# Normalised convolution, softmax attention and expert layers over a batch of images

A Trainium2 kernel in raw Bass, and a series of changes to it. Each change is traced through the code, then its result is given.

The attention phase runs four stages (`normalize`, `prepare`, `attend`, `norms`) on up to four consecutive images at once, and a rolled `Fori` covers the steady state. `timeline` gives every step a place, and `walk` emits the steps in sorted order on the tensor, scalar, vector and GPSIMD engines, so the order of the steps in each of these queues follows from the places. The tensor engine writes scores to three PSUM banks, row maxima and projections to two, and the convolution, the norm statistics of `normalize` and `prepare`, and the values of an image to the bank `x0`. The scalar engine takes exponentials and logarithms, while the vector and GPSIMD engines do elementwise work and reductions. Hand-written semaphores whose targets come from `im.count` or `place.m` order the engines; the expert phase then reads the stored results from DRAM.

## The inputs

The reference program's inputs, by name, type and shape:

~~~text
x: float32 [32, 64, 56, 56]
L0_conv_weight: float32 [64, 64, 3, 3]
L1_attn_W_q: float32 [64, 32]
L1_attn_W_k: float32 [64, 32]
L1_attn_W_v: float32 [64, 32]
L1_attn_W_o: float32 [32, 64]
L1_attn_b_o: float32 [64]
L1_ffn_Wr: float32 [64, 8]
L1_ffn_br: float32 [8]
L1_ffn_W1: float32 [8, 64, 64]
L1_ffn_b1: float32 [8, 64]
L1_ffn_g1: float32 [8, 64]
L1_ffn_be1: float32 [8, 64]
L1_ffn_m1: float32 [8, 64]
L1_ffn_v1: float32 [8, 64]
L1_ffn_W2: float32 [8, 64, 64]
L1_ffn_b2: float32 [8, 64]
L1_ffn_g2: float32 [8, 64]
L1_ffn_be2: float32 [8, 64]
L1_ffn_m2: float32 [8, 64]
L1_ffn_v2: float32 [8, 64]
L1_ffn_Wo: float32 [8, 64, 64]
L1_ffn_bo: float32 [8, 64]
~~~

## The kernel

This version passes the check below. Parts that the changes do not touch are left out, as marked.

~~~python
import numpy as np
import concourse.bass as bass
from concourse import mybir
from contextlib import ExitStack
F32, F32R = mybir.dt.float32, mybir.dt.float32r
ALU, ACT, AX = mybir.AluOpType, mybir.ActivationFunctionType, mybir.AxisListType
P = 128
C = 64
HW = 56
PAIRS = HW // 2
HALF = PAIRS * HW
S = 2 * HALF
U = 32
HID, EXP = 64, 8
EP = EXP // 2
CH = 4
CW = HALF // CH
CP = PAIRS // CH
QC = 8
QW = HALF // QC
KB = -(-S // P)
SP = KB * P
MC = 7
MW = S // MC
KS = 3 * U
MR = 4
NMR = -(-KB // MR)
AHEAD = 5
PADW = HW + 2
RB = -(-HALF // P)
RW = RB * P
SCALE = 1.0 / float(np.sqrt(U))
N_M0 = 4 * CH + AHEAD * MR * MC + AHEAD
N_M = 4 * CH + KB * MC + NMR
STEPS = KB + 1
SLOT = QC * STEPS
DVE_LAG = 0.3
VALUE_AFTER = 3.1
PIECE_STEP = 3
NORM_STEP = 2.5
PROJ_STEP = 2
PROJECT_AT = 4
DIVIDE_STEP = 1.4
CONV_AT, NORMS_AT, STATS_AT = 3, 10, 85
def timeline(lag):
    order = []
    for c in range(QC):
        for k in range(0, KB, 2):
            order.append((c * STEPS + k, "attend", "score", (c, k)))
            if k + 1 < KB:
                order.append((c * STEPS + k + 1, "attend", "score", (c, k + 1)))
            order.append((c * STEPS + k + VALUE_AFTER, "attend", "value", (c, k)))
        end, stage = ((c + 1) * STEPS, "attend") if c + 1 < QC else (0, "norms")
        order.append((end + 1.5, stage, "gather", (c,)))
        order.append((end + PROJECT_AT + lag, stage, "project", (c,)))
        order += [(end + PROJECT_AT + 1 + DIVIDE_STEP * n + lag, stage, "divide", (c, n)) for n in range(4)]
    at = NORMS_AT
    for kind, q in (("mean", 0), ("mean", 1), ("var", 0), ("mean", 2), ("var", 1), ("mean", 3), ("var", 2), ("var", 3)):
        order.append((at + lag, "norms", kind, (q,)))
        if kind == "var":
            order.append((at + 5 + lag, "norms", "hi", (q,)))
        at += NORM_STEP
    order += [(STATS_AT + 2.5 * m, "normalize", "stats", (m,)) for m in range(MC)]
    at = STATS_AT + 2.5 * MC
    order += [(at + 1, "normalize", "moments", ()), (at + 5 + lag, "normalize", "pair", ()), (at + 8 + lag, "normalize", "shift", ())]
    order += [(at + 12 + 4 * r + lag, "normalize", "pad", (r,)) for r in range(CH)]
    at = CONV_AT
    for kind, q in (("conv", 0), ("mean", 0), ("conv", 1), ("var", 0), ("mean", 1), ("conv", 2), ("var", 1), ("mean", 2),
                    ("conv", 3), ("var", 2), ("mean", 3), ("var", 3)):
        order.append((at + lag, "prepare", kind, (q,)))
        if kind == "var":
            order += [(at + 7 + PROJ_STEP * n, "prepare", "proj", (q, n)) for n in range(4)]
        at += PIECE_STEP
    order += [(at + 5 + 3 * n + lag, "prepare", "values", (n,)) for n in range(2)]
    border = at + 12
    ahead = AHEAD * MR
    for b in range(KB):
        start, blocks, places, stage = (border, ahead, SLOT - 6 - border, "prepare") if b < ahead else (0.5, KB - ahead, border - 6, "attend")
        for m in range(MC):
            place = start + (b % ahead * MC + m) * places / (blocks * MC)
            order.append((place, stage, "max", (b, m)))
        if b % MR == MR - 1 or b == KB - 1:
            order.append((place + 1.3, stage, "blockmax", (b // MR,)))
            order.append((place + 2.6, stage, "negate", (b // MR,)))
            order.append((place + 4.2, stage, "row", (b // MR,)))
    return sorted(order, key=lambda entry: entry[0])
def rows_needed(c):
    return -(-(c + 1) * 2 * QW // (P * MR))
class Place:
    def __init__(self, slot, use, after):
        self.slot, self.use, self.after = slot, use, after
    def m(self, n):
        return n if self.slot is None else self.slot.count(N_M, N_M0 + n)
    def bank(self):
        return (self.use + (0 if self.slot is None else self.slot.c * N_M + N_M0)) % 2
class Image:
    def __init__(self, c, t=None):
        self.c, self.t, self.parity = c, t, c % 2
    def count(self, per, n):
        return self.c * per + n if self.t is None else self.t * (2 * per) + (self.c * per + n)
    def number(self):
        return self.c if self.t is None else self.t * 2 + self.c
def wait(engine, semaphore, value):
    if not isinstance(value, int) or value > 0:
        engine.wait_ge(semaphore, value)
def wait_apart(engine, semaphore, value, passed):
    wait(engine, semaphore, value)
    engine.sem_inc(passed, 1)
ACT_LAG = 0.8
def walk(engine, images, lag, step):
    order = timeline(lag)
    def slot(normalize, prepare, attend, norms):
        stages = {"normalize": normalize, "prepare": prepare, "attend": attend, "norms": norms}
        uses, after = {}, {}
        for _, stage, kind, args in order:
            if stages[stage] is not None:
                if kind in ("proj", "max", "row"):
                    uses[kind, args] = len(uses)
                elif kind == "blockmax":
                    after[kind, args] = uses["max", (min(args[0] * MR + MR, KB) - 1, MC - 1)] + 1
                elif kind == "score" and args[1] == 0:
                    needed = rows_needed(args[0]) - 1
                    after[kind, args] = 0 if needed < AHEAD else uses["row", (needed,)] + 1
        at = attend if attend is not None else norms
        for _, stage, kind, args in order:
            if stages[stage] is not None:
                place = Place(None if attend is None and norms is None else at, uses.get((kind, args)), after.get((kind, args)))
                step(stage, kind, stages[stage], place, *args)
    slot(Image(0), None, None, None)
    slot(Image(1), Image(0), None, None)
    slot(Image(2), Image(1), Image(0), None)
    loops = (images - 4) // 2
    with engine.Fori(0, loops) as t:
        for j in range(2):
            slot(Image(j + 3, t), Image(j + 2, t), Image(j + 1, t), Image(j, t))
    slot(Image(images - 1), Image(images - 2), Image(images - 3), Image(images - 4))
    slot(None, Image(images - 1), Image(images - 2), Image(images - 3))
    slot(None, None, Image(images - 1), Image(images - 2))
    slot(None, None, None, Image(images - 1))
def attention_phase(nc, images, x, conv_w, w_q, w_k, w_v, w_o, b_o, ident_in, block_in, pair_in, t2_dram, hi_dram, lo_dram, ident, feat):
# ... lines 141 to 143 left out
    with ctx:
        def sb(name, shape, dt=F32):
            return ctx.enter_context(nc.sbuf_tensor(name, shape, dt))
        def sem(name):
            return ctx.enter_context(nc.semaphore(name))
# ... lines 149 to 155 left out
        wq_st, wk_st = sb("wq_st", [P, 4, U]), sb("wk_st", [P, 4, U])
        wv_st = sb("wv_st", [P, U])
        wo_st, den_st = sb("wo_st", [P, C]), sb("den_st", [P, C])
        bo_col = sb("bo_col", [P, 1])
        xin = sb("xin", [P, S])
        xpk = sb("xpk", [P, HALF])
        pad = sb("pad", [P, HW + 2, PADW], F32R)
        stats, mv, mv2 = sb("stats", [P, MC, 6]), sb("mv", [P, 2]), sb("mv2", [P, 2])
        gm, gsq, gvar, gln, gs, gb = (sb(n, [P, 2]) for n in ("gm", "gsq", "gvar", "gln", "gs", "gb"))
        tres, xn = sb("tres", [P, HALF]), sb("xn", [P, HALF])
        sq, rstd = sb("sq", [P, 2, CW]), sb("rstd", [P, 2, CW])
        base = sb("base", [P, 2, HALF])
        qs = [sb(f"qs{j}", [P, SP], F32R) for j in range(2)]
        ks = [sb(f"ks{j}", [P, SP], F32R) for j in range(2)]
        vs = [sb(f"vs{j}", [P, KB, C]) for j in range(2)]
        part_max, block_max = sb("part_max", [P, KB, MC]), sb("block_max", [P, NMR * MR])
        neg_max = sb("neg_max", [P, KS + NMR * MR], F32R)
        probs = sb("probs", [P, 4, 2 * QW])
        osb = sb("osb", [P, 2, 2 * QW])
        rden, onorm = sb("rden", [P, QW]), sb("onorm", [P, QW])
        t2 = sb("t2", [P, 2, HALF])
        xn2 = sb("xn2", [P, HALF])
        sq2, rstd2 = sb("sq2", [P, 2, CW]), sb("rstd2", [P, 2, CW])
        hi, lo = sb("hi", [P, HALF], F32R), sb("lo", [P, HALF], F32R)
        pb = [ctx.enter_context(nc.psum_tensor(f"bank{j}", [P, 512], F32)) for j in range(8)]
        s_bank, o_bank, m_bank, x0, x1 = pb[0:3], pb[3], pb[4:6], pb[6], pb[7]
        conv_loaded, loaded_w, weights_ready, setup = sem("conv_loaded"), sem("loaded_w"), sem("weights_ready"), sem("setup")
        signs_ready, conv_turned, fills_done = sem("signs_ready"), sem("conv_turned"), sem("fills_done")
        x_loaded, xpk_loaded = sem("x_loaded"), sem("xpk_loaded")
        dve_chain, pool_chain, dve_passed, pool_passed = sem("dve_chain"), sem("pool_chain"), sem("dve_passed"), sem("pool_passed")
        moments_ready, pair_done, gvar_ready, gln_ready, gs_ready, gb_ready = (
            sem(n) for n in ("moments_ready", "pair_done", "gvar_ready", "gln_ready", "gs_ready", "gb_ready"))
        pad_hi, pad_lo = sem("pad_hi"), sem("pad_lo")
        conv_done, tres_ready, mean_done, cent_ready, sq_ready, var_done, rln_ready, rstd_ready, xn_ready, base_ready = (
            sem(n) for n in ("conv_done", "tres_ready", "mean_done", "cent_ready", "sq_ready", "var_done", "rln_ready", "rstd_ready", "xn_ready", "base_ready"))
        m_done, part_hi, m_used = sem("m_done"), sem("part_hi"), sem("m_used")
        v_done, v_ready = sem("v_done"), sem("v_ready")
        negmax_ready, row_done, row_ready = sem("negmax_ready"), sem("row_done"), sem("row_ready")
        s_done, p_ready, o_done, o_saved, proj_done, t2_ready = (sem(n) for n in ("s_done", "p_ready", "o_done", "o_saved", "proj_done", "t2_ready"))
        mean2_done, cent2_ready, sq2_ready, var2_done, rln2_ready, rstd2_ready, xn2_ready, feat_ready, hi_ready, lo_ready = (
            sem(n) for n in ("mean2_done", "cent2_ready", "sq2_ready", "var2_done", "rln2_ready", "rstd2_ready", "xn2_ready", "feat_ready", "hi_ready", "lo_ready"))
        t2_stored, hi_stored, lo_stored = sem("t2_stored"), sem("hi_stored"), sem("lo_stored")
        def proj_cols(tile, part, q, n):
            if n < 2:
                return tile[part, 0:S].rearrange("p (c a i) -> p c a i", a=2, i=QW)[:, q * CW // QW:(q + 1) * CW // QW, n, :]
            return tile[part, (n - 2) * HALF + q * CW:(n - 2) * HALF + (q + 1) * CW]
        def piece(tile, q):
            return tile[:, q * CW:(q + 1) * CW]
        with nc.Block() as block1:
            @block1.sync
            def _(sp):
                def load(dst, src):
                    sp.dma_start(dst, src).then_inc(loaded_w, 16)
                sp.dma_start(conv_raw[:], conv_w.rearrange("o i a b -> o i (a b)")).then_inc(conv_loaded, 16)
                load(ident[:], ident_in)
                load(block[:], block_in)
                load(pair[:], pair_in)
                for h in range(2):
                    rows = slice(h * C, (h + 1) * C)
                    for r in range(4):
                        load(wq_st[rows, r, :], w_q)
                        load(wk_st[rows, r, :], w_k)
                    load(wv_st[rows, :], w_v)
                    load(bo_col[rows, :], b_o.rearrange("(c a) -> c a", a=1))
                sp.wait_ge(fills_done, 1)
                load(wo_st[0:U, :], w_o)
# ... lines 222 to 234 left out
                def store(image):
                    n, par = image.number(), image.parity
                    def to(dram):
                        return dram[bass.ds(n, 1)].rearrange("i a c n -> (i a c) n")
                    sp.wait_ge(t2_ready, image.count(4 * QC, 4 * QC))
                    sp.dma_start(to(t2_dram), t2[:, par, :]).then_inc(t2_stored, 16)
                    sp.wait_ge(hi_ready, image.count(CH, CH))
                    sp.dma_start(to(hi_dram), hi[:].bitcast(F32)).then_inc(hi_stored, 16)
                    sp.wait_ge(lo_ready, image.count(CH, CH))
                    sp.dma_start(to(lo_dram), lo[:].bitcast(F32)).then_inc(lo_stored, 16)
                fetch(Image(0))
                fetch(Image(1))
# ... lines 247 to 261 left out
            def _(gp):
# ... lines 263 to 278 left out
                def step(stage, kind, im, place, *a):
# ... lines 280 to 289 left out
                    elif (stage, kind) == ("prepare", "var"):
                        q, = a
                        gp.wait_ge(rstd_ready, im.count(CH, q + 1))
                        gp.tensor_tensor(piece(xn, q), piece(xn, q), rstd[:, q % 2, :], ALU.mult).then_inc(xn_ready, 1)
                        gp.wait_ge(xn_ready, im.count(CH, q + 1))
                        gp.tensor_tensor(piece(base[:, im.parity, :], q), piece(tres, q), piece(xn, q), ALU.add).then_inc(base_ready, 1)
                    elif (stage, kind) == ("norms", "var"):
                        q, = a
# ... lines 298 to 307 left out
            def _(dve):
# ... lines 309 to 331 left out
                def step(stage, kind, im, place, *a):
# ... lines 333 to 337 left out
                    elif kind == "blockmax":
                        r, = a
                        blocks = slice(r * MR, min((r + 1) * MR, KB))
                        dve.wait_ge(m_used, place.m(place.after))
                        v.tensor_reduce(block_max[:, blocks], part_max[:, blocks, :], AX.X, ALU.max).then_inc(negmax_ready, 1)
                    elif kind == "negate":
                        r, = a
                        blocks = slice(r * MR, min((r + 1) * MR, KB))
                        dve.wait_ge(negmax_ready, im.count(2 * NMR, 2 * r + 1))
                        v.tensor_scalar(neg_max[:, KS + blocks.start:KS + blocks.stop], block_max[:, blocks], -1.0, None, ALU.mult).then_inc(negmax_ready, 1)
                    elif kind == "row":
                        r, = a
                        n0, n1 = r * MR * P, min((r + 1) * MR * P, S)
                        dve.wait_ge(m_done, place.m(place.use + 1))
                        v.tensor_copy(qs[par][KS:KS + 1, n0:n1], m_bank[place.bank()][KS:KS + 1, 0:n1 - n0]).then_inc(m_used, 1)
                    elif stage == "normalize":
                        if kind == "stats":
# ... lines 355 to 364 left out
                        elif kind == "pair":
                            dve.wait_ge(pair_done, im.count(1, 1))
                            v.tensor_copy(gm[:], x0[:, 0:2]).then_inc(dve_chain, 1)
                            dve.wait_ge(dve_chain, im.count(MC + 4, 2 + MC + 2))
                            v.tensor_tensor(gsq[:, 0:1], gm[:, 0:1], gm[:, 0:1], ALU.mult).then_inc(dve_chain, 1)
# ... lines 370 to 376 left out
                    elif stage == "prepare":
                        if kind == "conv":
                            q, = a
                            if q == 0:
                                dve.wait_ge(xpk_loaded, im.count(32, 32))
                            dve.wait_ge(conv_done, im.count(CH, q + 1))
                            v.tensor_tensor(piece(tres, q), x0[:, 0:CW], piece(xpk, q), ALU.add).then_inc(tres_ready, 1)
                        elif kind == "mean":
                            q, = a
                            dve.wait_ge(mean_done, im.count(CH, q + 1))
                            v.tensor_tensor(piece(xn, q), piece(tres, q), x0[:, 0:CW], ALU.subtract).then_inc(cent_ready, 1)
                        elif kind == "proj":
                            q, n = a
                            which = (qs, ks)[n // 2][par]
                            part = slice(U, 2 * U) if n < 2 else slice(2 * U, 3 * U)
                            dst, src = proj_cols(which, part, q, n), m_bank[place.bank()][part, 0:CW]
                            if n < 2:
                                src = src.rearrange("p (c i) -> p c i", i=QW)
                            dve.wait_ge(part_hi, im.count(4 * CH, 4 * q + n + 1))
                            v.tensor_tensor(dst, src, dst.bitcast(F32), ALU.subtract).then_inc(m_used, 1)
                    elif kind == "project":
                        c, = a
                        dve.wait_ge(proj_done, im.count(QC, c + 1))
                        if c == 0 and im.c:
                            wait(dve, t2_stored, im.count(16, -16))
                    elif kind == "divide":
                        c, n = a
                        cols = slice(c * QW, (c + 1) * QW)
                        if n < 2:
                            half = slice(n * QW // 2, (n + 1) * QW // 2)
                            v.reciprocal(rden[:, half], x1[:, QW + half.start:QW + half.stop]).then_inc(t2_ready, 1)
                            return
                        dve.wait_ge(t2_ready, im.count(4 * QC, 4 * c + n))
                        if n == 2:
                            v.tensor_tensor(onorm[:], x1[:, 0:QW], rden[:], ALU.mult).then_inc(t2_ready, 1)
                        else:
                            v.scalar_tensor_tensor(t2[:, par, cols], onorm[:], bo_col[:, 0:1], base[:, par, cols], ALU.add, ALU.add).then_inc(t2_ready, 1)
                    elif stage == "norms" and kind == "mean":
                        q, = a
                        if q == 0:
                            wait(dve, lo_ready, im.count(CH, 0))
                        dve.wait_ge(mean2_done, im.count(CH, q + 1))
                        v.tensor_tensor(piece(xn2, q), piece(t2[:, par, :], q), x1[:, 0:CW], ALU.subtract).then_inc(cent2_ready, 1)
                walk(dve, images, DVE_LAG, step)
            @block1.scalar
            def _(act):
# ... lines 423 to 425 left out
                def step(stage, kind, im, place, *a):
                    par = im.parity
                    if stage == "normalize":
                        if kind == "pair":
# ... lines 430 to 433 left out
                        elif kind == "pad":
                            r, = a
                            if r == 0:
                                act.wait_ge(gb_ready, im.count(1, 1))
                                wait(act, conv_done, im.count(CH, 0))
                            rows = slice(1 + r * HW // CH, 1 + (r + 1) * HW // CH)
                            cols = slice(r * S // CH, (r + 1) * S // CH)
                            s.activation(pad[:, rows, 1:1 + HW], xin[:, cols].rearrange("c (h w) -> c h w", w=HW), ACT.Identity,
                                         bias=gb[:, 0:1], scale=gs[:, 0:1]).then_inc(pad_hi, 1)
                    elif stage == "prepare":
                        if kind == "mean":
                            q, = a
                            act.wait_ge(cent_ready, im.count(CH, q + 1))
                            s.activation(sq[:, q % 2, :], piece(xn, q), ACT.Square).then_inc(sq_ready, 1)
                        elif kind == "var":
                            q, = a
                            act.wait_ge(var_done, im.count(CH, q + 1))
                            s.activation(rstd[:, q % 2, :], x0[:, 0:CW], ACT.Ln, bias=eps5[:]).then_inc(rln_ready, 1)
                            act.wait_ge(rln_ready, im.count(CH, q + 1))
                            s.activation(rstd[:, q % 2, :], rstd[:, q % 2, :], ACT.Exp, scale=-0.5).then_inc(rstd_ready, 1)
                        elif kind == "proj":
                            q, n = a
                            src = m_bank[place.bank()][0:KS, 0:CW]
                            if n < 2:
                                src = src.rearrange("p (c i) -> p c i", i=QW)
                            act.wait_ge(m_done, place.m(place.use + 1))
                            s.activation(proj_cols((qs, ks)[n // 2][par], slice(0, KS), q, n), src, ACT.Copy).then_inc(part_hi, 1)
                        elif kind == "values":
                            n, = a
                            act.wait_ge(v_done, im.count(2, n + 1))
                            b0, b1 = (0, 13) if n == 0 else (13, KB - 1)
                            last = s.activation(vs[par][:, b0:b1, 0:U], x0[:, 0:(b1 - b0) * U].rearrange("p (b u) -> p b u", u=U), ACT.Copy)
                            if n == 1:
                                last = s.activation(vs[par][0:S - b1 * P, b1, 0:U], x0[0:S - b1 * P, (b1 - b0) * U:(b1 - b0 + 1) * U], ACT.Copy)
                            last.then_inc(v_ready, 1)
                    elif kind == "score":
                        c, k = a
                        n = c * KB + k
                        act.wait_ge(s_done, im.count(QC * KB, n + 1))
                        s.activation(probs[:, n % 4, :], s_bank[n % 3][:, 0:2 * QW], ACT.Exp, scale=SCALE).then_inc(p_ready, 1)
                    elif kind == "gather":
                        c, = a
                        act.wait_ge(o_done, im.count(QC, c + 1))
                        s.activation(osb[:, c % 2, :], o_bank[:, 0:2 * QW], ACT.Copy).then_inc(o_saved, 1)
                    elif stage == "norms" and kind != "divide":
                        q, = a
                        if kind == "mean":
                            act.wait_ge(cent2_ready, im.count(CH, q + 1))
                            s.activation(sq2[:, q % 2, :], piece(xn2, q), ACT.Square).then_inc(sq2_ready, 1)
                        elif kind == "var":
                            act.wait_ge(var2_done, im.count(CH, q + 1))
                            s.activation(rstd2[:, q % 2, :], x1[:, 0:CW], ACT.Ln, bias=eps5[:]).then_inc(rln2_ready, 1)
                            act.wait_ge(rln2_ready, im.count(CH, q + 1))
                            s.activation(rstd2[:, q % 2, :], rstd2[:, q % 2, :], ACT.Exp, scale=-0.5).then_inc(rstd2_ready, 1)
                        elif kind == "hi":
                            act.wait_ge(xn2_ready, im.count(CH, q + 1))
                            if q == 0:
                                wait(act, hi_stored, im.count(16, 0))
                            s.activation(piece(hi, q), piece(xn2, q), ACT.Copy).then_inc(hi_ready, 1)
                walk(act, images, ACT_LAG, step)
            @block1.tensor
            def _(pe):
                mm = nc.tensor.matmul
                pe.wait_ge(loaded_w, 16 * (3 + 2 * 10 + 2))
                pe.wait_ge(signs_ready, 1)
                for tap in range(9):
                    if tap >= 2:
                        pe.wait_ge(weights_ready, tap - 1)
                    mm(m_bank[tap % 2][:, 0:C], conv_sign[:, tap, :, :].rearrange("o h i -> o (h i)"), ident[0:C, 0:C], start=True, stop=True).then_inc(conv_turned, 1)
                pe.wait_ge(weights_ready, 9)
                pe.wait_ge(setup, 1)
                def step(stage, kind, im, place, *a):
                    par = im.parity
                    if kind == "max":
# ... lines 508 to 510 left out
                        wait(pe, m_used, place.m(place.use - 1))
                        mm(m_bank[place.bank()][:, 0:MW], qs[par][0:KS, b * P:(b + 1) * P], ks[par][0:KS, m * MW:(m + 1) * MW], start=True, stop=True).then_inc(m_done, 1)
                    elif kind == "row":
                        r, = a
# ... lines 515 to 519 left out
                    elif kind == "score":
# ... lines 521 to 523 left out
                        if k % 2 and k >= 3:
                            pe.wait_ge(p_ready, im.count(QC * KB, c * KB + k - 2))
                        mm(s_bank[(c * KB + k) % 3][:, 0:2 * QW], ks[par][0:KS + 1, k * P:(k + 1) * P], qs[par][0:KS + 1, c * 2 * QW:(c + 1) * 2 * QW],
                           start=True, stop=True).then_inc(s_done, 1)
                    elif kind == "value":
                        c, k = a
                        if k == 0:
                            wait(pe, o_saved, im.count(QC, c))
                        pe.wait_ge(p_ready, im.count(QC * KB, c * KB + min(k + 2, KB)))
                        for h in range(2):
                            half = slice(h * C, (h + 1) * C)
# ... lines 535 to 551 left out
                    elif stage == "norms" and kind != "divide":
                        q, = a
                        if kind == "mean":
# ... lines 555 to 558 left out
                            else:
                                pe.wait_ge(rln2_ready, im.count(CH, q - 1))
                            mm(x1[:, 0:CW], block[:], piece(t2[:, par, :], q), start=True, stop=True).then_inc(mean2_done, 1)
                        elif kind == "var":
                            if q < 3:
# ... lines 564 to 566 left out
                            pe.wait_ge(sq2_ready, im.count(CH, q + 1))
                            mm(x1[:, 0:CW], block[:], sq2[:, q % 2, :], start=True, stop=True).then_inc(var2_done, 1)
                    elif kind == "pair":
                        pe.wait_ge(moments_ready, im.count(1, 1))
                        wait(pe, v_ready, im.count(2, 0))
                        mm(x0[:, 0:2], pair[:], mv2[:], start=True, stop=True).then_inc(pair_done, 1)
                    elif kind == "conv":
                        q, = a
                        pe.wait_ge(pad_lo, im.count(CH, min(q + 2, CH)))
                        if q == 0:
                            pe.wait_ge(gvar_ready, im.count(1, 1))
                        else:
                            pe.wait_ge(cent_ready, im.count(CH, q))
                        for r in range(4):
                            for dx in range(3):
                                top = 2 * CP * q + r
                                last = mm(x0[:, 0:CW].rearrange("p (r w) -> p r w", w=HW), conv_st[:, r, dx, :],
                                          pad[:, top:top + 2 * CP - 1:2, dx:dx + HW], start=r + dx == 0, stop=r + dx == 5)
                        last.then_inc(conv_done, 1)
                    elif kind == "mean":
                        q, = a
                        pe.wait_ge(tres_ready, im.count(CH, q + 1))
                        if q:
                            pe.wait_ge(rln_ready, im.count(CH, q))
                        mm(x0[:, 0:CW], block[:], piece(tres, q), start=True, stop=True).then_inc(mean_done, 1)
                    elif kind == "var":
                        q, = a
                        if q < 3:
                            pe.wait_ge(tres_ready, im.count(CH, q + 2))
                        else:
                            pe.wait_ge(cent_ready, im.count(CH, CH))
                        pe.wait_ge(sq_ready, im.count(CH, q + 1))
                        mm(x0[:, 0:CW], block[:], sq[:, q % 2, :], start=True, stop=True).then_inc(var_done, 1)
                    elif kind == "proj":
                        q, n = a
                        if n == 0:
                            pe.wait_ge(xn_ready, im.count(CH, q + 1))
                        wait(pe, m_used, place.m(place.use - 1))
                        h, weights = n % 2, (wq_st, wk_st)[n // 2]
                        rows = slice(h * C, (h + 1) * C)
                        mm(m_bank[place.bank()][:, 0:CW], weights[rows].rearrange("p r u -> p (r u)"), xn[rows, q * CW:(q + 1) * CW], start=True, stop=True).then_inc(m_done, 1)
                    elif kind == "values":
                        n, = a
                        if n == 0:
                            pe.wait_ge(xn_ready, im.count(CH, CH))
                            pe.wait_ge(rln_ready, im.count(CH, CH))
                        else:
                            pe.wait_ge(v_ready, im.count(2, 1))
                        b0, b1 = (0, 13) if n == 0 else (13, KB)
                        for b in range(b0, b1):
                            at, end = b * P, min((b + 1) * P, S)
                            while at < end:
                                h, row = at // HALF, at % P
                                stop = min(end, (h + 1) * HALF, at + (P if row == 0 else 64 if row == 64 else 32))
                                last = mm(x0[row:row + stop - at, (b - b0) * U:(b - b0 + 1) * U], xn[h * C:(h + 1) * C, at - h * HALF:stop - h * HALF],
                                          wv_st[h * C:(h + 1) * C, :], start=True, stop=True)
                                at = stop
                        last.then_inc(v_done, 1)
                walk(pe, images, 0.0, step)
def rows_of(w):
    return w.rearrange("(e a) h k -> a h e k", a=2)
def expert_phase(nc, images, w_r, b_r, w1, b1, g1, be1, m1, v1, w2, b2, g2, be2, m2, v2, w3, b3, select_in,
                 t2_dram, hi_dram, lo_dram, out, ident, feat):
    out_rows = out.rearrange("i c (r a) w -> i a c r w", a=2)
    groups = images // 4
    ctx = ExitStack()
    with ctx:
        def sb(name, shape, dt=F32):
            return ctx.enter_context(nc.sbuf_tensor(name, shape, dt))
        def sem(name):
            return ctx.enter_context(nc.semaphore(name))
        eps3 = sb("eps3", [P, 1])
        select = sb("select", [EXP, EP, P])
        w1f = sb("w1f", [P, EXP * HID])
        w1h, w1l = sb("w1h", [P, EXP * HID], F32R), sb("w1l", [P, EXP * HID], F32R)
        w2f = sb("w2f", [P, EP, P])
        w3f = sb("w3f", [P, EP, C])
        g2row, v2row, r2row, s2row = (sb(n, [P, EXP * HID]) for n in ("g2row", "v2row", "r2row", "s2row"))
        cols = {n: sb("col_" + n, [P, EP]) for n in ("b1", "g1", "be1", "m1", "v1", "b2", "g2", "be2", "m2", "v2")}
        tmp = {n: sb("tmp_" + n, [P, EP]) for n in ("l1", "r1", "s1", "d1", "p1", "c1", "l2", "r2", "s2", "d2", "p2", "c2", "n2")}
        c2_st = sb("c2_st", [P, EP, EXP])
        b3f, b3w = sb("b3f", [EXP, C]), sb("b3w", [EXP, 2, C])
        wr_sb, br_row = sb("wr_sb", [P, EXP]), sb("br_row", [P, EXP])
        NB = 2 * RB
# ... lines 651 to 659 left out
        pb = [ctx.enter_context(nc.psum_tensor(f"ebank{j}", [P, 2, 512], F32)) for j in range(4)]
# ... lines 661 to 671 left out
        TURN_BANKS = -(-NB // 4)
        with nc.Block() as block2:
            @block2.sync
            def _(sp):
                def load(dst, src):
                    sp.dma_start(dst, src).then_inc(loaded, 16)
                load(select[:], select_in)
                for h in range(2):
# ... lines 680 to 682 left out
                    for name, src in (("b1", b1), ("g1", g1), ("be1", be1), ("m1", m1), ("v1", v1), ("b2", b2), ("g2", g2), ("be2", be2), ("m2", m2), ("v2", v2)):
                        sp.dma_start(cols[name][h * C:(h + 1) * C, :], src.rearrange("(e a) h -> a h e", a=2)[h], allow_slow_non_contiguous=True).then_inc(loaded, 16)
                load(b3f[:], b3)
                load(br_row[:], b_r.partition_broadcast(P))
# ... lines 687 to 691 left out
            LOADS = 16 * (1 + 2 * 13 + 4 + 2)
            @block2.gpsimd
            def _(gp):
                gp.memset(w2f[:], 0.0).then_inc(filled, 1)
                gp.memset(c2_st[:], 0.0)
                gp.memset(eps3[:], 1e-3).then_inc(filled, 1)
# ... lines 698 to 716 left out
                def link(ins):
                    links[0] += 1
                    ins.then_inc(chain, 1)
                    dve.wait_ge(chain, links[0])
# ... lines 721 to 776 left out
            def __init__(self, half, r, g=0):
                self.half, self.r, self.g = half, r, g
            def count(self, per, n):
                return self.half * (CH * groups * per) + self.r * (groups * per) + self.g * per + n
            def block_count(self, per, n):
                return self.half * (CH * per) + self.r * per + n
        def turns(engine, prologue, body, drain=None):
            with engine.Fori(0, 2) as half:
                with engine.Fori(0, CH) as r:
                    if prologue is not None:
                        prologue(Turn(half, r))
                    body(Turn(half, r, 0), False)
                    with engine.Fori(1, groups) as g:
                        body(Turn(half, r, g), True)
                    if drain is not None:
                        drain(Turn(half, r, groups))
        def part(dram, turn, j):
            return dram[bass.ds(turn.g * 4 + j, 1), bass.ds(turn.half, 1), :, bass.ds(turn.r * CW, CW)].rearrange("i a c n -> (i a c) n")
        with nc.Block() as block3:
# ... lines 796 to 825 left out
            def _(act):
                s = nc.scalar
                def prologue(turn):
                    act.wait_ge(fin_ready[1], turn.block_count(groups, 0))
                    act.wait_ge(res_ready[1], turn.block_count(groups, 0))
                    for e in range(EP + 1):
                        act.wait_ge(gate_done, turn.block_count(EP + 1, e + 1))
                        s.activation(gate_w[:, e, :] if e < EP else bias_w[:], bank4[:, e % 2, 0:CW], ACT.Copy).then_inc(gate_saved, 1)
                def body(turn, _):
                    for n in range(2 * EP):
                        act.wait_ge(a_half, turn.count(2 * EP, n + 1))
                        e = n % EP
                        s.activation(h1[:, n % 2, :, :], bank1[:, :, 0:CW], ACT.Relu, bias=tmp["c1"][:, e:e + 1], scale=tmp["s1"][:, e:e + 1]).then_inc(h1_ready, 1)
# ... lines 839 to 854 left out
                def finish(turn, p):
                    now, p = turn.count(1, p + 1 if p == 0 else 0), p % 2
                    dve.wait_ge(c_done[p], now)
                    dve.wait_ge(res_ready[p], now)
                    dve.wait_ge(stored[p], now * 32 - 32)
                    v.tensor_tensor(fin[:, p, :], bank3[:, p, 0:CW], res[:, p, :], ALU.add).then_inc(fin_ready[p], 1)
                def drain(turn):
                    finish(turn, -1)
                turns(dve, None, body, drain)
            @block3.tensor
            def _(pe):
                mm = nc.tensor.matmul
                def prologue(turn):
                    for e in range(EP + 1):
                        wait_apart(pe, gate_saved, turn.block_count(EP + 1, max(e - 1, 0)), gate_passed)
                        weights = select[:, e, :] if e < EP else b3w[:].rearrange("e a c -> e (a c)")
                        mm(bank4[:, e % 2, 0:CW], weights, gates_t[:, bass.ds(turn.half * RW + turn.r * CW, CW)], start=True, stop=True).then_inc(gate_done, 1)
                def layer1(turn, n):
                    p, e = n // EP, n % EP
                    if e == 0:
                        pe.wait_ge(xs_loaded[p], turn.count(64, 64))
                    pe.wait_ge(h1_ready, turn.count(2 * EP, n))
                    for j in range(2):
                        mm(bank1[:, j, 0:CW], w1h[:, e * P:(e + 1) * P], xs[:, 2 * p + j, :], start=True, stop=False)
                        last = mm(bank1[:, j, 0:CW], w1l[:, e * P:(e + 1) * P], xs[:, 2 * p + j, :], start=False, stop=True)
                    last.then_inc(a_half, 1)
                def layer2(turn, n):
                    pe.wait_ge(h1_ready, turn.count(2 * EP, n + 1))
                    if n >= 0:
                        pe.wait_ge(h2_ready, turn.count(2 * EP, max(n - 1, 0)))
                    for j in range(2):
                        last = mm(b_bank[n % 2][:, j, 0:CW], w2f[:, n % EP, :], h1[:, n % 2, j, :], start=True, stop=True)
                        if j == 0 and n % EP == EP - 1:
                            last.then_inc(a_done[n // EP % 2], 1)
                    last.then_inc(b_done, 1)
                def layer3(turn, n):
                    p, e = n // EP % 2, n % EP
                    if e == 0:
                        pe.wait_ge(fin_ready[p], turn.count(1, 0))
                    pe.wait_ge(h2_ready, turn.count(2 * EP, n + 1))
                    for j in range(2):
                        last = mm(bank3[j * C:(j + 1) * C, p, 0:CW], w3f[:, e, :], h2[:, n % 2, j, :], start=e == 0, stop=e == EP - 1)
                    if e == EP - 1:
                        last.then_inc(c_done[p], 1)
                def body(turn, carried):
                    for n in range(2 * EP):
                        layer1(turn, n)
                        if n >= 1 or carried:
                            layer2(turn, n - 1)
                        if n >= 2 or carried:
                            layer3(turn, n - 2)
                def drain(turn):
                    layer2(turn, -1)
                    layer3(turn, -2)
                    layer3(turn, -1)
                turns(pe, prologue, body, drain)
def build(nc, images, x, conv_w, w_q, w_k, w_v, w_o, b_o, w_r, b_r, w1, b1, g1, be1, m1, v1,
          w2, b2, g2, be2, m2, v2, w3, b3, ident_in, block_in, pair_in, select_in, out):
    t2_dram = nc.dram_tensor("t2_dram", (images, 2, C, HALF), F32).ap()
    hi_dram = nc.dram_tensor("hi_dram", (images, 2, C, HALF), F32).ap()
    lo_dram = nc.dram_tensor("lo_dram", (images, 2, C, HALF), F32).ap()
    with nc.sbuf_tensor("ident", [P, P], F32) as ident, nc.sbuf_tensor("feat", [P, RW], F32) as feat:
        attention_phase(nc, images, x, conv_w, w_q, w_k, w_v, w_o, b_o, ident_in, block_in, pair_in, t2_dram, hi_dram, lo_dram, ident, feat)
        expert_phase(nc, images, w_r, b_r, w1, b1, g1, be1, m1, v1, w2, b2, g2, be2, m2, v2, w3, b3, select_in,
                     t2_dram, hi_dram, lo_dram, out, ident, feat)
INPUTS = ["x", "L0_conv_weight", "L1_attn_W_q", "L1_attn_W_k", "L1_attn_W_v", "L1_attn_W_o", "L1_attn_b_o", "L1_ffn_Wr", "L1_ffn_br",
          "L1_ffn_W1", "L1_ffn_b1", "L1_ffn_g1", "L1_ffn_be1", "L1_ffn_m1", "L1_ffn_v1",
          "L1_ffn_W2", "L1_ffn_b2", "L1_ffn_g2", "L1_ffn_be2", "L1_ffn_m2", "L1_ffn_v2", "L1_ffn_Wo", "L1_ffn_bo"]
def constants():
    n = np.arange(P)
    ident = np.eye(P, dtype=np.float32)
    block = (n[:, None] // C == n[None, :] // C).astype(np.float32) / C
    pair = (n[:, None] // 2 == n[None, :] // 2).astype(np.float32) / 2
    expert = 2 * np.arange(EP)[:, None] + n[None, :] // HID
    select = (np.arange(EXP)[:, None, None] == expert[None]).astype(np.float32)
    return {"ident": ident, "block": block, "pair": pair, "select": select}
def kernel(**inputs):
# ... lines 932 to 935 left out
    for name, a in [(n, inputs[n]) for n in INPUTS] + list(constants().items()):
        a = np.ascontiguousarray(a)
        arrays[f"in_{name}_dram"] = a
        args.append(nc.dram_tensor(f"in_{name}_dram", a.shape, F32, kind="ExternalInput").ap())
    shape = tuple(inputs["x"].shape)
    out = nc.dram_tensor("out_dram", shape, F32, kind="ExternalOutput").ap()
# ... lines 942 to 945 left out
~~~

## The check

Each version is built for the chip and then run in the instruction-level simulator with its race detector on. The run must end, and the outputs must be finite and agree with the reference within bounds. A version can fail by a data race (a PSUM bank conflict among them), a semaphore race, a deadlock, NaN or inf, wrong values, a read of memory that it has not written, or a refusal by the build. The simulator fills memory that was never written with NaN and refuses most reads of bytes that still belong to an earlier tile.

## Change 1, to the kernel above

~~~diff
--- before.py
+++ after.py
@@ -32,6 +32,10 @@
 SCALE = 1.0 / float(np.sqrt(U))
 N_M0 = 4 * CH + AHEAD * MR * MC + AHEAD
 N_M = 4 * CH + KB * MC + NMR
+SPLIT = HALF // P
+TURNS = [[(slice(0, P), 0, SPLIT), (slice(0, U), SPLIT, SPLIT + 1)],
+         [(slice(U, 2 * U), SPLIT, SPLIT + 1), (slice(2 * U, P), SPLIT, SPLIT + 1),
+          (slice(0, P), SPLIT + 1, KB - 1), (slice(0, 2 * U), KB - 1, KB)]]
 STEPS = KB + 1
 SLOT = QC * STEPS
 DVE_LAG = 0.3
@@ -189,6 +193,7 @@
         conv_done, tres_ready, mean_done, cent_ready, sq_ready, var_done, rln_ready, rstd_ready, xn_ready, base_ready = (
             sem(n) for n in ("conv_done", "tres_ready", "mean_done", "cent_ready", "sq_ready", "var_done", "rln_ready", "rstd_ready", "xn_ready", "base_ready"))
         m_done, part_hi, m_used = sem("m_done"), sem("part_hi"), sem("m_used")
+        values_passed = sem("values_passed")
         v_done, v_ready = sem("v_done"), sem("v_ready")
         negmax_ready, row_done, row_ready = sem("negmax_ready"), sem("row_done"), sem("row_ready")
         s_done, p_ready, o_done, o_saved, proj_done, t2_ready = (sem(n) for n in ("s_done", "p_ready", "o_done", "o_saved", "proj_done", "t2_ready"))
@@ -199,6 +204,8 @@
             if n < 2:
                 return tile[part, 0:S].rearrange("p (c a i) -> p c a i", a=2, i=QW)[:, q * CW // QW:(q + 1) * CW // QW, n, :]
             return tile[part, (n - 2) * HALF + q * CW:(n - 2) * HALF + (q + 1) * CW]
+        def turn_view(rows, at, size):
+            return xn[rows, :].rearrange("c (g i) -> c g i", i=U)[:, at // U:at // U + 4 * (size - 1) + 1:4, :]
         def piece(tile, q):
             return tile[:, q * CW:(q + 1) * CW]
         with nc.Block() as block1:
@@ -394,6 +401,13 @@
                                 src = src.rearrange("p (c i) -> p c i", i=QW)
                             dve.wait_ge(part_hi, im.count(4 * CH, 4 * q + n + 1))
                             v.tensor_tensor(dst, src, dst.bitcast(F32), ALU.subtract).then_inc(m_used, 1)
+                        elif kind == "values":
+                            n, = a
+                            dve.wait_ge(v_done, im.count(2, n + 1))
+                            for rows, b0, b1 in TURNS[n]:
+                                at = (b0 - n * SPLIT) * U
+                                last = v.transpose(vs[par][rows, b0:b1, 0:U], x0[rows, at:at + (b1 - b0) * U].rearrange("p (b u) -> p b u", u=U))
+                            last.then_inc(v_ready, 1)
                     elif kind == "project":
                         c, = a
                         dve.wait_ge(proj_done, im.count(QC, c + 1))
@@ -458,14 +472,6 @@
                                 src = src.rearrange("p (c i) -> p c i", i=QW)
                             act.wait_ge(m_done, place.m(place.use + 1))
                             s.activation(proj_cols((qs, ks)[n // 2][par], slice(0, KS), q, n), src, ACT.Copy).then_inc(part_hi, 1)
-                        elif kind == "values":
-                            n, = a
-                            act.wait_ge(v_done, im.count(2, n + 1))
-                            b0, b1 = (0, 13) if n == 0 else (13, KB - 1)
-                            last = s.activation(vs[par][:, b0:b1, 0:U], x0[:, 0:(b1 - b0) * U].rearrange("p (b u) -> p b u", u=U), ACT.Copy)
-                            if n == 1:
-                                last = s.activation(vs[par][0:S - b1 * P, b1, 0:U], x0[0:S - b1 * P, (b1 - b0) * U:(b1 - b0 + 1) * U], ACT.Copy)
-                            last.then_inc(v_ready, 1)
                     elif kind == "score":
                         c, k = a
                         n = c * KB + k
@@ -609,18 +615,17 @@
                         n, = a
                         if n == 0:
                             pe.wait_ge(xn_ready, im.count(CH, CH))
-                            pe.wait_ge(rln_ready, im.count(CH, CH))
+                            wait_apart(pe, rln_ready, im.count(CH, CH), values_passed)
                         else:
-                            pe.wait_ge(v_ready, im.count(2, 1))
-                        b0, b1 = (0, 13) if n == 0 else (13, KB)
-                        for b in range(b0, b1):
-                            at, end = b * P, min((b + 1) * P, S)
-                            while at < end:
-                                h, row = at // HALF, at % P
-                                stop = min(end, (h + 1) * HALF, at + (P if row == 0 else 64 if row == 64 else 32))
-                                last = mm(x0[row:row + stop - at, (b - b0) * U:(b - b0 + 1) * U], xn[h * C:(h + 1) * C, at - h * HALF:stop - h * HALF],
-                                          wv_st[h * C:(h + 1) * C, :], start=True, stop=True)
-                                at = stop
+                            wait_apart(pe, v_ready, im.count(2, 1), values_passed)
+                        rows = slice(n * C, (n + 1) * C)
+                        for j in range(4):
+                            blocks = [b for b in range(KB) if n * HALF <= b * P + j * U < (n + 1) * HALF and b * P + j * U < S]
+                            at = blocks[0] * P + j * U - n * HALF
+                            to = (blocks[0] - n * SPLIT) * U
+                            size = len(blocks)
+                            moving = turn_view(rows, at, size)
+                            last = mm(x0[j * U:(j + 1) * U, to:to + size * U], wv_st[rows, :], moving, start=True, stop=True)
                         last.then_inc(v_done, 1)
                 walk(pe, images, 0.0, step)
 def rows_of(w):
~~~

The change makes `wv_st` the stationary operand of the values matmuls, so `x0` receives values feature-major, and moves the copy into `vs` from scalar activations to vector transposes listed in `TURNS`. Two things are to be checked: whether the `TURNS` blocks match the `x0` columns written and the `vs` blocks needed, and whether `v_done` and `v_ready` keep `x0` writes and reads apart across engines.

`SPLIT` is 1568 // 128 = 12. For n = 0, quarter j = 0 lists blocks 0–12 and the others 0–11, starting at column 0. `TURNS[0]` reads columns 0–383 on all rows and 384–415 on rows 0–31. For n = 1 the quarters list blocks 13–24, 12–24, 12–23 and 12–23, each at column (b − 12) · 32. `TURNS[1]` reads block 12 on rows 32–127, blocks 13–23 on all rows and block 24 on rows 0–63. Each quadrant of `x0` has features on rows and tokens on columns, so transposing its 32-by-32 blocks makes `vs` token-major, each piece once.

Values 0 waits for `rln_ready` 4, the last `Ln` read of `x0`. `v_done` sits on the last of four matmuls, which complete in program order by the Trainium skill's TensorE page. `v_ready` sits on the last transpose of a queue that its PSUM page calls strict FIFO. Values 1 waits for `im.count(2, 1)`, and the next image's `pair` waits for `im.count(2, 0)`, two per earlier image. Writes and reads of `x0` alternate.

Verdict: it passes the check.

Result: the version passed the check.

## Change 2, on top of change 1

~~~diff
--- before.py
+++ after.py
@@ -472,6 +472,14 @@
                                 src = src.rearrange("p (c i) -> p c i", i=QW)
                             act.wait_ge(m_done, place.m(place.use + 1))
                             s.activation(proj_cols((qs, ks)[n // 2][par], slice(0, KS), q, n), src, ACT.Copy).then_inc(part_hi, 1)
+                        elif kind == "values":
+                            n, = a
+                            act.wait_ge(v_done, im.count(2, n + 1))
+                            b0, b1 = (0, 13) if n == 0 else (13, KB - 1)
+                            last = s.activation(vs[par][:, b0:b1, 0:U], x0[:, 0:(b1 - b0) * U].rearrange("p (b u) -> p b u", u=U), ACT.Copy)
+                            if n == 1:
+                                last = s.activation(vs[par][0:S - b1 * P, b1, 0:U], x0[0:S - b1 * P, (b1 - b0) * U:(b1 - b0 + 1) * U], ACT.Copy)
+                            last.then_inc(v_ready, 1)
                     elif kind == "score":
                         c, k = a
                         n = c * KB + k
~~~

The change gives the scalar engine's `step` a values branch that copies `x0` into `vs` and increments `v_ready`, while the vector engine keeps its transposing values branch. Two things are to be checked: whether every element of `vs[par]` ends up token-major with its writes ordered, and whether `v_ready` reaches each count in `im.count(2, ...)` only when the `x0` reads it stands for are finished.

The vector branch transposes `x0` into `vs[par]`, and the new scalar branch copies `x0` there untransposed. Both wait for the same `v_done` count, and neither branch waits for the other. `x0` has features on its rows here, so the copy writes feature-major data, unordered against the transposes. The first place does not hold.

Each branch ends in `last.then_inc(v_ready, 1)`, so an image adds four where `im.count(2, ...)` allows two. Values 1 may pass its wait after one engine's increment while the other still reads `x0`. The second place fails too.

A third place comes before both: the copy's source. For n = 0 it reads `x0[:, 0:(b1 - b0) * U]`, 13 · 32 = 416 columns on 128 partitions. The values matmuls write 416 columns on rows 0–31 only; rows 32–127 get 12 blocks, columns 0–383. Earlier, `conv`, `mean` and `var` wrote `x0[:, 0:CW]`, 392 columns. In image 0, columns 392–415 of rows 32–127 are unwritten when the copy reads them. If the copy runs before the transposes, that read is refused before either of the other two faults can be reported.

Verdict: it reads memory that it has not written, or goes out of bounds.

Result: the version read memory that it had not written, or went out of bounds.

~~~text
RuntimeError: Attempt to read data for psum tensor bank6 (id: 7) accessed memory that's partially uninitialized
~~~

## Change 3, on top of change 1

~~~diff
--- before.py
+++ after.py
@@ -401,13 +401,6 @@
                                 src = src.rearrange("p (c i) -> p c i", i=QW)
                             dve.wait_ge(part_hi, im.count(4 * CH, 4 * q + n + 1))
                             v.tensor_tensor(dst, src, dst.bitcast(F32), ALU.subtract).then_inc(m_used, 1)
-                        elif kind == "values":
-                            n, = a
-                            dve.wait_ge(v_done, im.count(2, n + 1))
-                            for rows, b0, b1 in TURNS[n]:
-                                at = (b0 - n * SPLIT) * U
-                                last = v.transpose(vs[par][rows, b0:b1, 0:U], x0[rows, at:at + (b1 - b0) * U].rearrange("p (b u) -> p b u", u=U))
-                            last.then_inc(v_ready, 1)
                     elif kind == "project":
                         c, = a
                         dve.wait_ge(proj_done, im.count(QC, c + 1))
~~~

The change removes the values branch from the vector engine's `step`, which held the transposes from `x0` into `vs` and their increment of `v_ready`. Two things are to be checked: whether `v_ready` still reaches the counts that the tensor engine waits for in its values and pair steps, and whether `vs[par]` is written for each image before the value matmuls read it.

In the version it starts from, `last.then_inc(v_ready, 1)` stands in the vector engine's values branch, the scalar engine's branch having been taken out when the transposes came in. Deleting it leaves `v_ready` at 0. Image 0 is prepared in `slot(Image(1), Image(0), None, None)`. Values 0 passes, since it waits for `xn_ready` 4 and `rln_ready` 4. Values 1 waits for `v_ready` at `im.count(2, 1)` = 1, and the tensor engine parks there.

The deleted transposes were also what filled `vs[par]`, but no value matmul is reached: image 0 attends only in the following slot.

The other engines then stop in turn. Values 1 has place 47 on the tensor engine, the projection q = 3 and n = 2 ties with it but is listed first, and the last projection, q = 3 and n = 3, has place 49, so 15 projections have raised `m_done` to 15. The scalar engine waits for `m_done` 16 before its last projection copy. The vector engine waits for `part_hi` 16, which that copy would supply. The scalar engine's `pad` steps for image 1 come later still. Nothing left can raise `v_ready`, so the run never ends.

Verdict: it deadlocks.

Result: the version deadlocked.

~~~text
DeadlockException: Deadlock detected!
simulate(): machine quiescent with 20 timeline(s) still parked — deadlock:
  core 0 I-274: parked on SemWait { wait: SyncWait { sync_type: semaphore, id: 119, ant_name: Some("pad_hi"), wait_mode: sem_ge_imm, wait_value: Some(5), wait_reg: None }, receive_overhead_ns: 8 }
  core 0 I-4976: parked on SemWait { wait: SyncWait { sync_type: semaphore, id: 131, ant_name: Some("m_done"), wait_mode: sem_ge_imm, wait_value: Some(16), wait_reg: None }, receive_overhead_ns: 8 }
  core 0 I-4978: parked on DeviceAcquire { device: Engine { engine: Activation, component: WAIT_STAGE }, role: OTHER, parts: DeviceParts { mask: 65535, mode: 0 } }
  core 0 I-4980: parked on DeviceAcquire { device: Engine { engine: Activation, component: WAIT_STAGE }, role: OTHER, parts: DeviceParts { mask: 65535, mode: 0 } }
[cut]
~~~
